# A change to a kernel

A Trainium2 kernel in raw Bass. Each change is traced through the code before it is run; then its result is given, and at the end why.

## The inputs

From the reference program:

~~~python
kernel_name = 'mk_gnn_preln_d2_gnn_r16_19786e'
_drawn_inputs = setup_inputs
def setup_inputs(seed: int=0):
    np.random.seed(seed)
    _w = jnp.asarray
    def _rec_inputs():
        import jax
        import jax.numpy as jnp
        _gk = jax.random.key(seed)
        x = -0.0001978 + 0.9998 * jax.random.normal(jax.random.fold_in(_gk, 1), (6250, 128), jnp.float32)
        _s = jax.random.randint(jax.random.fold_in(_gk, 2), (100000,), 0, 6250, jnp.int32)
        _d = jax.random.randint(jax.random.fold_in(_gk, 3), (100000,), 0, 6250, jnp.int32)
        _loop = jnp.arange(6250, dtype=jnp.int32)
        src = jnp.concatenate([_s, _d, _loop])
        dst = jnp.concatenate([_d, _s, _loop])
        _o = jnp.argsort(dst, stable=True)
        src = src[_o]
        dst = dst[_o]
        return (x, src, dst)
    x, src, dst = _rec_inputs()
    def _L0_gnn_setup():
        import jax, jax.numpy as jnp
        import numpy as np
        N_NODES = 3125
        N_EDGES = 50000
        D_MODEL = 128
        N_HEAD = 8
        key = jax.random.key(seed)
        k_e, k_x, k_q, k_k, k_v = jax.random.split(key, 5)
        bound = float(np.sqrt(6.0 / (D_MODEL + D_MODEL)))
        return {'edge_index': jax.random.randint(k_e, (2, N_EDGES), 0, N_NODES, dtype=jnp.int64), 'embeds': jax.random.normal(k_x, (N_NODES, D_MODEL), dtype=jnp.float32), 'Wq': jax.random.uniform(k_q, (D_MODEL, D_MODEL), jnp.float32, -bound, bound), 'Wk': jax.random.uniform(k_k, (D_MODEL, D_MODEL), jnp.float32, -bound, bound), 'Wv': jax.random.uniform(k_v, (D_MODEL, D_MODEL), jnp.float32, -bound, bound), 'gamma': jnp.ones((D_MODEL,), jnp.float32), 'beta': jnp.zeros((D_MODEL,), jnp.float32), 'n_head': N_HEAD}
    _L0_gnn_all = _L0_gnn_setup()
    _L0_gnn_in = {k: v for k, v in _L0_gnn_all.items() if k in ('Wq', 'Wk', 'Wv', 'gamma', 'beta')}
    del _L0_gnn_all
    def _L1_gnn_setup():
        import jax, jax.numpy as jnp
        import numpy as np
        N_NODES = 2500
        N_EDGES = 40000
        D_FEAT = 128
        key = jax.random.key(seed)
        k1, k2, k3, k4 = jax.random.split(key, 4)
        x = jax.random.normal(k1, (N_NODES, D_FEAT), dtype=jnp.float32)
        beta = jax.random.uniform(k2, (1,), dtype=jnp.float32)
        row = jax.random.randint(k3, (N_EDGES,), 0, N_NODES)
        col = (row + 1 + jax.random.randint(k4, (N_EDGES,), 0, N_NODES - 1)) % N_NODES
        edge_index = jnp.stack([row, col]).astype(jnp.int64)
        return {'x': x, 'beta': beta, 'edge_index': edge_index}
    _L1_gnn_all = _L1_gnn_setup()
    _L1_gnn_in = {k: v for k, v in _L1_gnn_all.items() if k in ('beta',)}
    del _L1_gnn_all
    return {'x': x, 'src': src, 'dst': dst, 'L0_gnn_Wq': _L0_gnn_in['Wq'], 'L0_gnn_Wk': _L0_gnn_in['Wk'], 'L0_gnn_Wv': _L0_gnn_in['Wv'], 'L0_gnn_gamma': _L0_gnn_in['gamma'], 'L0_gnn_beta': _L0_gnn_in['beta'], 'L1_gnn_beta': _L1_gnn_in['beta']}
def setup_inputs(seed=0):
    import zlib
    import numpy as np
    out = dict(_drawn_inputs(seed))
    spreads = {'L0_gnn_gamma': (1.0, 0.2), 'L0_gnn_beta': (0.0, 0.1)}
    factors = {}
    for name, (base, spread) in spreads.items():
        noise = np.random.default_rng([zlib.crc32(name.encode()), seed]).standard_normal(out[name].shape)
        drawn = base * np.exp(spread * noise) if base else spread * noise
        out[name] = jnp.asarray(drawn.astype(out[name].dtype))
    for name, factor in factors.items():
        out[name] = (out[name] * factor).astype(out[name].dtype)
    return out
~~~

## The kernel

This version passes the check below. Parts that the changes do not touch are left out, as marked.

~~~python
import concourse.bass as bass
from concourse import mybir
from contextlib import ExitStack
P = 128
N = 6250
D = 128
HEADS = 8
HD = D // HEADS
E = 206250
NBLK = (N + P - 1) // P
NPAD = NBLK * P
NBUK = NBLK + 1
TAIL = N - (NBLK - 1) * P
LASTB = NBLK - 1
STEP = 10
CHUNK = 90
SPC = CHUNK // STEP
SIGN_AT, STAGE_AT, ROWS_AT, ADDR_AT, HOT_AT, ROWI_AT = 1, 3, 5, 7, 3, 8
WHOLE_AT = (1,)
MULTIPLIED = CHUNK // STEP - len(WHOLE_AT)
TURN_AT, PROJECT_AT, MEANS_AT, SQUARES_AT = (0, 4), (2, 6), (5, 6, 7), 9
LEAD, PEEL = 2, 2
QT = 2
CSTORE = 3
NCHUNK = 18
COLS = NCHUNK * CHUNK
LASTROW = E - (P - 1) * COLS
PAD_SRC = P * NBLK
BATCH = 10
BATCHES = CHUNK // BATCH
BRING = 3
GT = 4
GE = GT * P
ROW = GT
CG = (P * CHUNK + NBUK * (ROW - 1) + ROW * P - 1) // (ROW * P)
ALL_ROWS = (E + NCHUNK * NBLK * (ROW - 1)) // ROW
GROUPS = (ALL_ROWS + NBLK * (P - 1)) // P
ROOM = GROUPS + NCHUNK * CG
NT = GT * GROUPS
PACK = 256
# ... lines 41 to 47 stand in the diff
f32 = mybir.dt.float32
bf16 = mybir.dt.bfloat16
i32 = mybir.dt.int32
ALU = mybir.AluOpType
ACT = mybir.ActivationFunctionType
AX_X = mybir.AxisListType.X
ds = bass.ds
def need(eng, semaphore, value):
    if isinstance(value, int) and value <= 0:
        return
    eng.wait_ge(semaphore, value)
class Chain:
    def __init__(self, eng, semaphore):
        self.eng, self.semaphore, self.count = eng, semaphore, 0
    def __call__(self, instruction):
        self.count += 1
        instruction.then_inc(self.semaphore, 1)
        self.eng.wait_ge(self.semaphore, self.count)
def over(ap, n):
    return ap.unsqueeze(2).broadcast_to((ap.shape[0], ap.shape[1], n))
def under(ap, n):
    return ap.unsqueeze(1).broadcast_to((ap.shape[0], n, ap.shape[1]))
def sort_and_project(nc, mem, dram, ins):
    src, dst, x, wq, wk, wv, gamma, beta, cos_beta = ins
    with ExitStack() as ctx:
        def sb(name, shape, dt=f32):
            return ctx.enter_context(nc.sbuf_tensor(name, shape, dt))
        def sem(name):
            return ctx.enter_context(nc.semaphore(name))
        iota, ident, x_sb, q_sb = mem["iota"], mem["ident"], mem["x"], mem["q"]
        h_sb = mem["h"][:, 0:NBLK * D].rearrange("p (t f) -> p t f", f=D)
        slots, loc_f, blkid, gb_sb, cb_sb = mem["slots"], mem["loc"], mem["blkid"], mem["gb"], mem["cb"]
        PS = mem["psum"]
# ... lines 81 to 96 left out
        row_no = mem["slot_words"][:, 0:CG * P].bitcast(f32)
        hot_words = mem["acc"][:, 0:3 * NBUK * CHUNK // 2].bitcast(bf16)
        hot = hot_words[:, 0:2 * NBUK * CHUNK].rearrange("p (r b c) -> p r b c", r=2, c=CHUNK)
        bucket_no = hot_words[:, 2 * NBUK * CHUNK:3 * NBUK * CHUNK].rearrange("p (b c) -> p b c", c=CHUNK)
        start = sb("start", [P, CG * P], bf16)
        iota_g = start[:, 0:2 * GROUPS].bitcast(f32)
        ge = start[:, 2 * GROUPS:3 * GROUPS]
# ... lines 104 to 127 left out
        rows = sb("rows", [NBUK, NCHUNK])
        before = sb("before", [NBUK, NCHUNK])
        first = sb("first", [NBUK, NCHUNK])
# ... lines 131 to 158 left out
        s_hot = sem("s_hot")
# ... lines 160 to 178 left out
        s_row = [sem("s_row0"), sem("s_row1")]
# ... lines 180 to 210 left out
        block = ctx.enter_context(nc.Block())
# ... lines 212 to 236 left out
        def _(sp):
# ... lines 238 to 251 left out
            sp.dma_start(cnt[:, :].rearrange("b (k j) -> b k j", j=STEP),
                         dram["counts"].rearrange("k (b j) -> b k j", j=STEP)).then_inc(s_cntb, 16)
# ... lines 254 to 258 left out
            for r in range(2):
                sp.dma_start(offrow[:, r:r + 1, :], dram["offs"][:, r:r + 1, :]).then_inc(s_row[r], 16)
            def stores(t, r):
                for half in range(2):
                    tiles = tiles_of(t, r, half)
                    if tiles:
                        s, first_tile, n = tiles
                        sp.wait_ge(s_hnow, s + 1)
                        sp.dma_start(h_sb[:, ds(first_tile, n), :], h_now[:, half, 0:n, :]).then_inc(s_hd[half], 16)
# ... lines 268 to 274 left out
            def loads(t, r):
                if not (isinstance(t, int) and t == NCHUNK // 2 - 1):
                    sp.wait_ge(s_rank, SPC * (2 * t + r) + 1)
                    sp.dma_start(offrow[:, r:r + 1, :], dram["offs"][:, ds(2 * t + r + 2, 1), :]).then_inc(s_row[r], 16)
# ... lines 279 to 288 left out
        def _(pool):
# ... lines 290 to 292 left out
            nc.gpsimd.memset(ident[:, :], 0.0).then_inc(s_pool, 1)
# ... lines 294 to 336 left out
        def _(pe):
# ... lines 338 to 340 left out
            for ch in range(NCHUNK):
                pe.wait_ge(s_hot, ch + 1)
                need(pe, s_cntrow, ch - 3)
                for m in range(SPC):
                    last = nc.tensor.matmul(cnt_ps[ch % 4], ones_b[:, :], hot[:, ch % 2, :, m * STEP:(m + 1) * STEP],
                                            start=(m == 0), stop=(m == SPC - 1))
                last.then_inc(s_cnt, 1)
            pe.wait_ge(s_gcount, 2)
            nc.tensor.matmul(base_ps, tri[0:NBUK, 0:NBUK], bk[:, 1:2], start=True, stop=True)
            nc.tensor.matmul(first_ps, tri[0:NBUK, 0:NBUK], rows[:, :], start=True, stop=True).then_inc(s_base, 1)
# ... lines 351 to 355 left out
            def rank(t, r, m):
                ch = 2 * t + r
                need(pe, s_ranked, SPC * ch + m)
                if m == 0:
                    pe.wait_ge(s_hot, NCHUNK + ch + 1)
                    pe.wait_ge(s_row[r], 16 * t + 16)
# ... lines 362 to 367 left out
            def rows_of(t, r):
# ... lines 369 to 372 left out
                for g in range(CG):
                    last = nc.tensor.matmul(row_ps[:, 3 * g:3 * g + 3], start[0:NBUK, g * P:(g + 1) * P],
                                            step_b[:, ds(ch, 1), :].rearrange("p o k -> p (o k)"),
                                            start=True, stop=True)
                last.then_inc(s_rows, 1)
            def project(tiles, half, turn):
                s, first_tile, n = tiles
                if turn:
                    pe.wait_ge(s_hnow, s + 1)
                    need(pe, s_hTc, s)
                    for k in range(n):
                        last = nc.tensor.transpose(hT_ps[:, k * P:(k + 1) * P], h_now[:, half, k, :], ident[:, :])
                    last.then_inc(s_hT, 1)
                else:
# ... lines 387 to 390 left out
                    for k in range(n):
                        last = nc.tensor.matmul(qkv_ps[k], hT[:, k * P:(k + 1) * P], w_sb[:, :], start=True, stop=True)
                    last.then_inc(s_qkv, 1)
            def chunk(t, r):
                ch, following, next_but_one = 2 * t + r, after(t, r, 1), after(t, r, 2)
                need(pe, s_stage, ch - 1)
                for b in range(BATCHES):
# ... lines 398 to 411 left out
                    for c in range(BATCH):
                        last = nc.tensor.matmul(place_ps[r], to_part[:, k, c, :], to_place[:, k, c, :],
# ... lines 414 to 426 left out
        def _(act):
# ... lines 428 to 431 left out
            def squares(a, b):
                act.wait_ge(s_mean, len(MEANS_AT))
                for t in range(a, min(b, NBLK)):
                    nc.scalar.activation(q_sb[:, t, :], x_sb[:, t, :], ACT.Square, bias=stat[:, 0, t:t + 1],
                                         accum_out=stat[:, 1, t:t + 1]).then_inc(s_sq, 1)
# ... lines 437 to 460 left out
            def chunk(t, r):
                ch, following = 2 * t + r, after(t, r, 1)
                act.wait_ge(s_pknow, ch + 1)
                for b in range(BATCHES):
                    k, q = b % BRING, BATCHES * ch + b
                    for half in range(2):
                        tiles = tiles_of(t, r, half)
                        if tiles and b == TURN_AT[half]:
# ... lines 469 to 471 left out
                            for tile in range(n):
                                last = nc.scalar.activation(
# ... lines 474 to 477 left out
                    if b not in WHOLE_AT:
                        act.wait_ge(s_equal, q + 1)
                        for c in range(BATCH):
                            last = nc.scalar.activation(to_place[:, k, c, :], is_place[:, k, :, c], ACT.Copy,
# ... lines 482 to 509 left out
        def _(dve):
# ... lines 511 to 604 left out
            def total(t, r, m):
                k, q = (SPC * r + m) % 2, SPC * (2 * t + r) + m
                dve.wait_ge(s_ranked, q + 1)
                nc.vector.reduce_sum(pos_f[:, m * STEP:(m + 1) * STEP],
                                     ranked[:, k, :].rearrange("p (c b) -> p c b", c=STEP),
                                     AX_X).then_inc(s_pos, 1)
            def row_numbers(t, r):
                dve.wait_ge(s_rows, 2 * t + r + 1)
                nc.vector.reduce_sum(row_f[:, :], row_ps.rearrange("p (g k) -> p g k", k=3), AX_X).then_inc(s_rowsread, 1)
            def split(t, r):
# ... lines 615 to 624 left out
                tt(place_b[:, r, :], pos_g[:, :], pos_s[:, :], ALU.add).then_inc(s_split, 1)
            def addresses(t, r):
                ch = 2 * t + r
                dve.wait_ge(s_rowsread, ch + 1)
                stt(row_i[:, 0, :], row_f[:, :], 0.5, rho[:, :], ALU.mult, ALU.add).then_inc(s_rowi, 1)
# ... lines 630 to 634 left out
                stt(addr[:, r, :], row_i[:, 1, :], float(ROOM), row_i[:, 2, :],
                    ALU.mult, ALU.add).then_inc(s_addr, 1)
            def chunk(t, r):
                ch, following, next_but_one = 2 * t + r, after(t, r, 1), after(t, r, 2)
                dve.wait_ge(s_split, 5 * ch + 5)
                for b in range(BATCHES):
                    k, q, col = b % BRING, BATCHES * ch + b, BATCH * b
                    dve.wait_ge(s_used, q + 1)
                    tt(is_place[:, k, :, :], under(place_b[:, r, col:col + BATCH], CG * ROW),
                       place_no[:, :, :], ALU.is_equal).then_inc(s_equal, 1)
                    if following:
                        pick(*following, b)
                    if b in WHOLE_AT:
                        dve.wait_ge(s_equal, q + 1)
                        dve.wait_ge(s_pknow, ch + 1)
                        tt(to_place[:, k, :, :].rearrange("p c n -> p n c"), is_place[:, k, :, :],
                           under(pk_now[:, r, col:col + BATCH], CG * ROW), ALU.mult).then_inc(s_whole, 1)
                    tt(to_part[:, k, :, :], over(pos_r[:, r, col:col + BATCH], P),
                       under(iota[:, :], BATCH), ALU.is_equal).then_inc(s_topart, 1)
# ... lines 654 to 679 left out
            nc.vector.tensor_copy(blkid[:, :], gid[:, :]).then_inc(s_gidread, 1)
# ... lines 681 to 688 left out
def walk(eng, step, ring, first=-2, drain=4, peel=1):
    whole = (GROUPS - ring) // ring
    for i in range(first, peel * ring):
        step(i, i % ring, i // ring)
    with eng.Fori(peel, whole) as t:
        for u in range(ring):
            step(ring * t + u, u, t)
    for i in range(ring * whole, GROUPS + drain):
        step(i, i % ring, i // ring)
def inside(g):
    return not isinstance(g, int) or 0 <= g < GROUPS
def block_of(eng, blkid, g):
    return eng.value_load(blkid[0:1, ds(g, 1)], min_val=0, max_val=LASTB)
def gather_groups(pool, ring, table, G, idx, s_idx, s_read, s_gat, s_go):
    def step(i, u, t):
# ... lines 704 to 712 left out
    walk(pool, step, ring, first=0, drain=0)
def rows_of_groups(sp, ring, row_loc, s_read, s_row, dram):
    def step(i, u, t):
        if inside(i):
            need(sp, s_read, i - ring + 1)
            sp.dma_start(row_loc[:, u % ring, :], dram["loc_rows"][ds(i, 1), :].broadcast_to((P, GE))).then_inc(s_row[u % ring], 16)
    walk(sp, step, ring, first=0, drain=0)
def layer0_edges(nc, mem, dram):
    with ExitStack() as ctx:
        def sb(name, shape, dt=f32):
            return ctx.enter_context(nc.sbuf_tensor(name, shape, dt))
        def sem(name):
            return ctx.enter_context(nc.semaphore(name))
        iota, ident, q_sb = mem["iota"], mem["ident"], mem["q"]
        slots, loc_f, blkid, acc = mem["slots"], mem["loc"], mem["blkid"], mem["acc"]
        acc = acc[:, 0:NBLK * AW0]
        part_no = mem["part_no"]
        PS = mem["psum"]
        G = sb("kv_rows", [P, RING0, GT, 2 * D])
        idx = sb("idx_ring", [P, RING0, GT], i32)
        hot = sb("hot0", [P, NEAR, GE])
        hotT = sb("hotT0", [P, NEAR, GE])
        row_loc = sb("row_loc0", [P, NEAR, GE], bf16)
        by_tile = sb("by_tile", [P, SLABS, P], bf16)
        prod = sb("prod0", [P, GE])
# ... lines 738 to 740 left out
        Q_ps = [PS[:, 512 * k:512 * k + GE] for k in range(NEAR)]
        S_ps = [PS[:, 512 * k:512 * k + AW0] for k in range(NEAR, 2 * NEAR)]
# ... lines 743 to 751 left out
        s_row = [sem(f"s_row0_{k}") for k in range(NEAR)]
        s_hot = sem("s_hot0")
        s_hotT = sem("s_hotT0")
        s_q = sem("s_q0")
        s_prod = sem("s_prod0")
# ... lines 757 to 760 left out
        s_sum = sem("s_sum0")
        s_acc = sem("s_acc0")
        block = ctx.enter_context(nc.Block())
# ... lines 764 to 767 left out
        def _(sp):
            sp.wait_ge(s_bytile, 1)
            sp.dma_start(loc_tiles[0:whole * P, :].rearrange("(k t) e -> t k e", t=P), by_tile[:, 0:whole, :]).then_inc(s_stored, 16)
            sp.wait_ge(s_bytile, 2)
            sp.dma_start(loc_tiles[whole * P:NT, :], by_tile[0:rest, whole, :]).then_inc(s_stored, 16)
            sp.wait_ge(s_stored, 32)
            rows_of_groups(sp, NEAR, row_loc, s_hotT, s_row, dram)
        @block.gpsimd
        def _(pool):
            nc.gpsimd.iota(part_no[:, :], [[0, 1]], base=0, channel_multiplier=1,
                           allow_small_or_imprecise_dtypes=True).then_inc(s_part, 1)
            gather_groups(pool, RING0, dram["kv"], G, idx, s_idx, s_vx, s_gat, s_go)
        @block.scalar
        def _(act):
            def indices(g, u):
                if inside(g):
                    nc.scalar.copy(idx[:, u, :], slots[:, ds(GT * g, GT)]).then_inc(s_idx, 1)
            for g in range(RING0):
                indices(g, g)
            act.wait_ge(s_turned, 1)
            nc.scalar.activation(by_tile[:, 0:whole, :], tile_ps[:, 0:whole, :], ACT.Copy).then_inc(s_bytile, 1)
            nc.scalar.activation(by_tile[0:rest, whole, :], tile_ps[0:rest, whole, :], ACT.Copy).then_inc(s_bytile, 1)
            def step(i, u, t):
                if inside(i):
                    v = u % NEAR
                    act.wait_ge(s_clip, i + 1)
                    need(act, s_sum, i + 1 - NEAR)
                    nc.scalar.activation(vx[:, v, :, D:AW0], clip[:, v, :].rearrange("p (j h) -> p j h", h=HEADS),
                                         ACT.Exp).then_inc(s_ex, 1)
                    indices(i + RING0, u)
            walk(act, step, RING0, first=0, drain=0)
        @block.tensor
        def _(pe):
            for k in range(SLABS):
                w = min(P, NT - k * P)
                last = nc.tensor.transpose(tile_ps[0:w, k, :], loc_f[:, k * P:k * P + w], ident[:, :])
            last.then_inc(s_turned, 1)
            pe.wait_ge(s_bytile, 2)
            def step(i, u, t):
                if inside(i + 3):
                    k = (u + 3) % NEAR
                    blk = block_of(pe, blkid, i + 3)
                    pe.wait_ge(s_hotT, i + 4)
                    need(pe, s_prod, i + 4 - NEAR)
                    for j in range(GT):
                        last = nc.tensor.matmul(Q_ps[k][:, j * P:(j + 1) * P], hotT[:, k, j * P:(j + 1) * P],
                                                q_sb[:, ds(blk, 1), :].rearrange("p o f -> p (o f)"),
                                                start=True, stop=True)
                    last.then_inc(s_q, 1)
                if inside(i - 3):
                    k = (u - 3) % NEAR
                    pe.wait_ge(s_vx, i - 2)
                    pe.wait_ge(s_hot, i - 2)
                    need(pe, s_acc, i - 2 - NEAR)
                    for j in range(GT):
                        last = nc.tensor.matmul(S_ps[k], hot[:, k, j * P:(j + 1) * P],
                                                vx[:, k, j, :], start=(j == 0), stop=(j == GT - 1))
                    last.then_inc(s_sum, 1)
            walk(pe, step, RING0, first=-3, drain=3)
        @block.vector
        def _(dve):
            nc.vector.memset(acc[:, :], 0.0).then_inc(s_zero, 1)
            dve.wait_ge(s_zero, 1)
            dve.wait_ge(s_part, 1)
            def step(i, u, t):
                if inside(i + 4):
                    k = u % NEAR
                    turn = (RING0 // NEAR) * t + u // NEAR + 1
                    dve.wait_ge(s_row[k], 16 * (turn + 1))
                    need(dve, s_q, i + 5 - NEAR)
                    nc.vector.tensor_scalar(hotT[:, k, :], row_loc[:, k, :], part_no[:, 0:1], None,
                                            ALU.is_equal).then_inc(s_hotT, 1)
                if inside(i):
                    dve.wait_ge(s_gat[u], 16 * GT * (t + 1))
                    dve.wait_ge(s_q, i + 1)
                    need(dve, s_red, i)
                    nc.vector.tensor_tensor(prod[:, :].rearrange("p (j f) -> p j f", f=D),
                                            Q_ps[u % NEAR].rearrange("p (j f) -> p j f", f=D),
                                            G[:, u, :, 0:D], ALU.mult).then_inc(s_prod, 1)
                if inside(i - 2):
# ... lines 848 to 851 left out
                    nc.vector.tensor_tensor(v[:, :, 0:D].rearrange("p j (h d) -> p j h d", d=HD),
                                            G[:, (u - 2) % RING0, :, D:2 * D].rearrange("p j (h d) -> p j h d", d=HD),
                                            v[:, :, D:AW0].unsqueeze(3).broadcast_to((P, GT, HEADS, HD)),
                                            ALU.mult).then_inc(s_vx, 1)
                if inside(i):
                    dve.wait_ge(s_prod, i + 1)
                    need(dve, s_clip, i + 1 - NEAR)
                    nc.vector.reduce_sum(att[:, u % NEAR, :],
                                         prod[:, :].rearrange("p (a d) -> p a d", d=HD), AX_X).then_inc(s_red, 1)
                if inside(i - 2):
                    nc.vector.tensor_tensor(hot[:, k, :].rearrange("p (j n) -> p j n", n=P),
                                            over(loc_f[:, ds(GT * (i - 2), GT)], P), under(iota[:, :], GT),
                                            ALU.is_equal).then_inc(s_hot, 1)
# ... lines 865 to 869 left out
                if inside(i - 5):
                    blk = block_of(dve, blkid, i - 5)
                    dve.wait_ge(s_sum, i - 4)
                    need(dve, s_acc, i - 5)
                    rows = acc[:, ds(blk * AW0, AW0)]
                    nc.vector.tensor_tensor(rows, rows, S_ps[(u - 5) % NEAR], ALU.add).then_inc(s_acc, 1)
            walk(dve, step, RING0, first=-4, drain=5)
def between_layers(nc, mem, dram):
    with ExitStack() as ctx:
        def sb(name, shape, dt=f32):
            return ctx.enter_context(nc.sbuf_tensor(name, shape, dt))
        def sem(name):
            return ctx.enter_context(nc.semaphore(name))
        x_sb, q_sb, gb, cb = mem["x"], mem["q"], mem["gb"], mem["cb"]
        h_sb = mem["h"][:, 0:NBLK * D].rearrange("p (t f) -> p t f", f=D)
        acc = mem["acc"][:, 0:NBLK * AW0].rearrange("p (t f) -> p t f", f=AW0)
        table = mem["acc"][:, 0:NBLK * TW].rearrange("p (t f) -> p t f", f=TW)
        sums = mem["h"][:, :].rearrange("p (t f) -> p t f", f=AW1)
# ... lines 888 to 899 left out
        block = ctx.enter_context(nc.Block())
        @block.sync
        def _(sp):
            sp.wait_ge(s_tab, 1)
            sp.dma_start(dram["h1"].rearrange("(t p) f -> p t f", p=P), table[:, :, :]).then_inc(s_h1, 16)
            sp.wait_ge(s_h1, 16)
        @block.scalar
        def _(act):
            for n, (centred, square) in enumerate(((q_sb, h_sb), (h_sb, q_sb), (table[:, :, 0:D], q_sb))):
                act.wait_ge(s_centred, n + 1)
                nc.scalar.activation(square[:, :, :], centred[:, :, :], ACT.Square).then_inc(s_sq, 1)
                act.wait_ge(s_var, n + 1)
                nc.scalar.activation(std[:, :], var[:, :], ACT.Sqrt).then_inc(s_std, 1)
        @block.vector
        def _(dve):
            link = Chain(dve, s_v)
            tt, ts = nc.vector.tensor_tensor, nc.vector.tensor_scalar
            def normalise(src, centred, squares, n, eps):
                link(nc.vector.reduce_sum(mean[:, :], src, AX_X))
                link(ts(mean[:, :], mean[:, :], 1.0 / D, None, ALU.mult))
                tt(centred[:, :, :], src, over(mean[:, :], D), ALU.subtract).then_inc(s_centred, 1)
                dve.wait_ge(s_sq, n)
                link(nc.vector.reduce_sum(var[:, :], squares[:, :, :], AX_X))
                ts(var[:, :], var[:, :], 1.0 / D, eps, ALU.mult, ALU.add).then_inc(s_var, 1)
                dve.wait_ge(s_std, n)
                link(nc.vector.reciprocal(rstd[:, :], std[:, :]))
            link(ts(rden[:, :, :], acc[:, :, D:AW0], 1e-8, None, ALU.add))
            link(nc.vector.reciprocal(rden[:, :, :], rden[:, :, :]))
            heads = "p t (h d) -> p t h d"
            link(tt(q_sb[:, :, :].rearrange(heads, d=HD), acc[:, :, 0:D].rearrange(heads, d=HD),
                    rden[:, :, :].unsqueeze(3).broadcast_to((P, NBLK, HEADS, HD)), ALU.mult))
            link(tt(q_sb[:, :, :], q_sb[:, :, :], h_sb[:, :, :], ALU.add))
            normalise(q_sb[:, :, :], q_sb, h_sb, 1, 1e-6)
            link(tt(q_sb[:, :, :], q_sb[:, :, :], over(rstd[:, :], D), ALU.mult))
            link(tt(q_sb[:, :, :], q_sb[:, :, :], under(gb[:, 0, :], NBLK), ALU.mult))
            link(tt(q_sb[:, :, :], q_sb[:, :, :], under(gb[:, 1, :], NBLK), ALU.add))
            link(tt(x_sb[:, :, :], x_sb[:, :, :], q_sb[:, :, :], ALU.add))
            normalise(x_sb[:, :, :], h_sb, q_sb, 2, 1e-5)
            link(tt(h_sb[:, :, :], h_sb[:, :, :], over(rstd[:, :], D), ALU.mult))
            nc.vector.memset(table[:, :, D:D + 1], 1.0)
            ts(table[:, :, 0:D], h_sb[:, :, :], 0.0, None, ALU.max).then_inc(s_centred, 1)
            dve.wait_ge(s_sq, 3)
            nc.vector.reduce_sum(var[:, :], q_sb[:, :, :], AX_X).then_inc(s_var, 1)
            dve.wait_ge(s_std, 3)
            link(ts(std[:, :], std[:, :], 1e-30, None, ALU.max))
            link(nc.vector.reciprocal(rstd[:, :], std[:, :]))
            nc.vector.tensor_copy(table[:, :, D + 1:TW], rstd[:, :].unsqueeze(2)).then_inc(s_tab, 1)
            link(ts(mean[:, :], rstd[:, :], cb[:, 0:1], None, ALU.mult))
            link(tt(q_sb[:, :, :], table[:, :, 0:D], over(mean[:, :], D), ALU.mult))
            link(ts(cb[:, 1:2], cb[:, 0:1], -1.0, None, ALU.mult))
            link(tt(cb[:, 2:3], cb[:, 0:1], cb[:, 1:2], ALU.max))
            link(ts(cb[:, 1:2], cb[:, 2:3], 1.01, 1e-3, ALU.mult, ALU.add))
            link(nc.vector.tensor_copy(sums[:, :, :], table[:, :, 0:AW1]))
            link(tt(var[:, :], var[:, :], rstd[:, :], ALU.mult))
            link(tt(var[:, :], var[:, :], mean[:, :], ALU.mult))
            link(ts(mem["top"][:, :], var[:, :], cb[:, 1:2], None, ALU.add))
def layer1_edges(nc, mem, dram):
    with ExitStack() as ctx:
        def sb(name, shape, dt=f32):
            return ctx.enter_context(nc.sbuf_tensor(name, shape, dt))
        def sem(name):
# ... lines 961 to 999 stand in the diff
        s_logit = sem("s_logit")
        s_hotl = sem("s_hotl")
        s_L = sem("s_L")
        s_gmax = sem("s_gmax")
        s_newtop = sem("s_newtop")
        s_fall = sem("s_fall")
        s_top = sem("s_top")
        s_corr = sem("s_corr")
        s_E = sem("s_E")
        s_below = sem("s_below")
        s_wgt = sem("s_wgt")
        s_hotw = sem("s_hotw")
# ... lines 1012 to 1017 stand in the diff
        @block.scalar
        def _(act):
            def indices(g, u):
                if inside(g):
                    nc.scalar.copy(idx[:, u, :], slots[:, ds(GT * g, GT)]).then_inc(s_idx, 1)
            for g in range(RING1):
                indices(g, g)
            def scaled(out, u, scale):
                for j in range(GT):
                    last = nc.scalar.activation(out[:, j * P:(j + 1) * P], hot[:, u, :, j],
# ... lines 1028 to 1164 stand in the diff
        s_v = ctx.enter_context(nc.semaphore("s_v2"))
        s_res = ctx.enter_context(nc.semaphore("s_res"))
        s_out = ctx.enter_context(nc.semaphore("s_out"))
        x_sb, q_sb = mem["x"], mem["q"]
        acc = mem["h"][:, :].rearrange("p (t f) -> p t f", f=AW1)
        half = LASTB // 2
        block = ctx.enter_context(nc.Block())
        @block.vector
        def _(dve):
            link = Chain(dve, s_v)
            sums = acc[:, :, D:AW1].rearrange("p t o -> p (t o)")
            link(nc.vector.reciprocal(den[:, :], sums))
            for a, b in ((0, half), (half, NBLK)):
                link(nc.vector.tensor_tensor(q_sb[:, a:b, :], acc[:, a:b, 0:D], over(den[:, a:b], D), ALU.mult))
                nc.vector.tensor_tensor(q_sb[:, a:b, :], q_sb[:, a:b, :], x_sb[:, a:b, :], ALU.add).then_inc(s_res, 1)
        @block.sync
        def _(sp):
            sp.wait_ge(s_res, 1)
            sp.dma_start(out[0:half * P, :].rearrange("(t p) f -> p t f", p=P), q_sb[:, 0:half, :]).then_inc(s_out, 16)
            sp.wait_ge(s_res, 2)
            sp.dma_start(out[half * P:LASTB * P, :].rearrange("(t p) f -> p t f", p=P),
                         q_sb[:, half:LASTB, :]).then_inc(s_out, 16)
            sp.dma_start(out[LASTB * P:N, :], q_sb[0:TAIL, LASTB, :]).then_inc(s_out, 16)
            sp.wait_ge(s_out, 48)
_INS = ["x", "src", "dst", "L0_gnn_Wq", "L0_gnn_Wk", "L0_gnn_Wv", "L0_gnn_gamma", "L0_gnn_beta", "L1_gnn_beta"]
def program(nc, x, src, dst, wq, wk, wv, gamma, beta, cos_beta, out):
    dram = {
# ... lines 1192 to 1194 left out
        "loc_rows": nc.dram_tensor("loc_rows", (GROUPS, GE), bf16).ap(),
# ... lines 1196 to 1198 left out
    with ExitStack() as ctx:
        def sb(name, shape, dt=f32):
            return ctx.enter_context(nc.sbuf_tensor(name, shape, dt))
        mem = {
            "iota": sb("iota", [P, P]),
            "part_no": sb("part_no", [P, 1]),
            "ident": sb("ident", [P, P]),
            "x": sb("x_sb", [P, NBLK, D]),
            "h": sb("h_sb", [P, NBLK * AW1]),
            "q": sb("q_sb", [P, NBLK, D]),
            "slot_words": sb("slot_words", [P, 2 * NT], i32),
            "blkid": sb("blkid", [1, GROUPS], i32),
            "acc": sb("acc", [P, max(NBLK * AW0, 3 * CHUNK * NBUK // 2)]),
# ... lines 1212 to 1214 left out
            "psum": ctx.enter_context(nc.psum_tensor("psum", [P, 4096], f32)),
        }
        mem["slots"] = mem["slot_words"][:, 0:NT]
        mem["loc"] = mem["slot_words"][:, NT:2 * NT].bitcast(f32)
        sort_and_project(nc, mem, dram, (src, dst, x, wq, wk, wv, gamma, beta, cos_beta))
        layer0_edges(nc, mem, dram)
        between_layers(nc, mem, dram)
        layer1_edges(nc, mem, dram)
        finish(nc, mem, out)
# ... lines 1224 to 1236 left out
~~~

## The check

Each version is built for the chip and then run in the instruction-level simulator with its race detector on. The run must end, and the outputs must be finite and agree with the reference within bounds. A version can fail by a data race, a semaphore race, a deadlock, NaN or inf, wrong values, a read of memory that it has not written, or a refusal by the build. The simulator fills memory that was never written with NaN and refuses most reads of bytes that still belong to an earlier tile.

## Change 1, to the kernel above

~~~diff
--- before.py
+++ after.py
@@ -41,7 +41,9 @@
 RING0 = 8
 NEAR = 4
 SLABS = -(-NT // P)
-RING1 = 8
+RING1 = 12
+SOON = 4
+TRIO = 3
 AW0 = D + HEADS
 AW1 = D + 1
 TW = D + 2
@@ -961,39 +963,38 @@
             return ctx.enter_context(nc.semaphore(name))
         iota, ident, q_sb = mem["iota"], mem["ident"], mem["q"]
         slots, loc_f, blkid, cb = mem["slots"], mem["loc"], mem["blkid"], mem["cb"]
+        part_no = mem["part_no"]
         acc = mem["h"]
+        hotT = mem["acc"][:, 0:RING1 * GE].rearrange("p (r e) -> p r e", e=GE)
         PS = mem["psum"]
         G = sb("h_rows", [P, RING1, GT, TW])
         idx = sb("idx_ring1", [P, RING1, GT], i32)
         loc_b = sb("loc_b", [P, NT], bf16)
         iota_j = sb("iota_j", [P, P, GT], bf16)
+        row_loc = sb("row_loc1", [P, SOON, GE], bf16)
         hot = sb("hot1", [P, RING1, P, GT], bf16)
-        ident_b = sb("ident_b", [P, P], bf16)
-        hotT = sb("hotT1", [P, RING1, GE])
         prod = sb("prod1", [P, GE])
-        cosb = sb("cosb", [P, 2, GT])
+        cosb = sb("cosb", [P, SOON, GT])
         logit = sb("logit", [P, RING1, GT])
-        hotl = sb("hotl", [P, 2, GE])
-        hotw = sb("hotw", [P, 2, GE])
+        hotl = sb("hotl", [P, TRIO, GE])
+        hotw = sb("hotw", [P, TRIO, GE])
         gmax = sb("gmax", [P, 1])
         top = mem["top"]
         newtop = sb("newtop", [P, RING1])
-        fall = sb("fall", [P, 2])
+        fall = sb("fall", [P, SOON])
         corr = sb("corr", [P, RING1])
-        below = sb("below", [P, 2, GT])
-        wgt = sb("wgt", [P, 2, GT])
-        T_ps = [PS[:, 512 * k:512 * k + GE // 2].bitcast(bf16) for k in (0, 1)]
-        Q_ps = [PS[:, 512 * k:512 * k + GE] for k in (2, 3)]
-        S_ps = [PS[:, 512 * k:512 * k + AW1] for k in (4, 5)]
-        L_ps = PS[:, 512 * 6:512 * 6 + GE]
-        E_ps = PS[:, 512 * 7:512 * 7 + GT]
+        below = sb("below", [P, SOON, GT])
+        wgt = sb("wgt", [P, SOON, GT])
+        Q_ps = [PS[:, 512 * k:512 * k + GE] for k in range(SOON)]
+        L_ps = [PS[:, 512 * k:512 * k + GE] for k in (4, 5)]
+        S_ps = [PS[:, 512 * k:512 * k + AW1] for k in (6, 7)]
+        E_ps = [PS[:, 512 * k + 256:512 * k + 256 + GT] for k in (6, 7)]
         s_idx = sem("s_idx1")
         s_gat = [sem(f"s_gat1_{k}") for k in range(RING1)]
         s_go = sem("s_go1")
-        s_identb = sem("s_identb")
+        s_row = [sem(f"s_row1_{k}") for k in range(SOON)]
         s_locb = sem("s_locb")
         s_hot = sem("s_hot1")
-        s_T = sem("s_T1")
         s_hotT = sem("s_hotT1")
         s_q = sem("s_q1")
         s_prod = sem("s_prod1")
@@ -1012,6 +1013,9 @@
         s_sum = sem("s_sum1")
         s_acc = sem("s_acc1")
         block = ctx.enter_context(nc.Block())
+        @block.sync
+        def _(sp):
+            rows_of_groups(sp, SOON, row_loc, s_hotT, s_row, dram)
         @block.gpsimd
         def _(pool):
             gather_groups(pool, RING1, dram["h1"], G, idx, s_idx, s_sum, s_gat, s_go)
@@ -1028,137 +1032,134 @@
                                                 ACT.Copy, scale=scale[:, j:j + 1])
                 return last
             def step(i, u, t):
-                if inside(i - 1):
-                    act.wait_ge(s_logit, i)
-                    need(act, s_L, i - 2)
-                    scaled(hotl[:, (u + 1) % 2, :], (u - 1) % RING1, logit[:, (u - 1) % RING1, :]).then_inc(s_hotl, 1)
-                if inside(i + 2):
-                    act.wait_ge(s_T, i + 3)
-                    need(act, s_E, i + 3 - RING1)
-                    nc.scalar.activation(hotT[:, (u + 2) % RING1, :], T_ps[u % 2], ACT.Copy).then_inc(s_hotT, 1)
-                if inside(i - 2):
-                    act.wait_ge(s_fall, i - 1)
-                    need(act, s_acc, i - 1 - RING1)
-                    w = (u - 2) % RING1
-                    nc.scalar.activation(corr[:, w:w + 1], fall[:, u % 2:u % 2 + 1], ACT.Exp).then_inc(s_corr, 1)
-                if inside(i - 3):
-                    p = (u + 1) % 2
-                    act.wait_ge(s_below, i - 2)
-                    nc.scalar.activation(wgt[:, p, :], below[:, p, :], ACT.Exp).then_inc(s_wgt, 1)
                 if inside(i):
                     act.wait_ge(s_prod, i + 1)
                     need(act, s_below, i + 1 - RING1)
-                    need(act, s_hotl, i + 1 - RING1)
-                    nc.scalar.activation(logit[:, u, :], cosb[:, u % 2, :], ACT.Identity,
+                    nc.scalar.activation(logit[:, u, :], cosb[:, u % SOON, :], ACT.Identity,
                                          bias=cb[:, 1:2]).then_inc(s_logit, 1)
                     indices(i + RING1, u)
-                if inside(i - 3):
-                    act.wait_ge(s_wgt, i - 2)
-                    need(act, s_sum, i - 4)
-                    scaled(hotw[:, p, :], (u - 3) % RING1, wgt[:, p, :]).then_inc(s_hotw, 1)
-            walk(act, step, RING1, drain=3, peel=2)
+                if inside(i - 7):
+                    k = (u - 7) % SOON
+                    act.wait_ge(s_below, i - 6)
+                    nc.scalar.activation(wgt[:, k, :], below[:, k, :], ACT.Exp).then_inc(s_wgt, 1)
+                if inside(i - 1):
+                    act.wait_ge(s_logit, i)
+                    act.wait_ge(s_hot, i)
+                    need(act, s_L, i - TRIO)
+                    scaled(hotl[:, (u - 1) % TRIO, :], (u - 1) % RING1,
+                           logit[:, (u - 1) % RING1, :]).then_inc(s_hotl, 1)
+                if inside(i - 7):
+                    act.wait_ge(s_wgt, i - 6)
+                    need(act, s_sum, i - 6 - TRIO)
+                    scaled(hotw[:, (u - 7) % TRIO, :], (u - 7) % RING1, wgt[:, k, :]).then_inc(s_hotw, 1)
+                if inside(i - 5):
+                    act.wait_ge(s_fall, i - 4)
+                    nc.scalar.activation(corr[:, (u - 5) % RING1:(u - 5) % RING1 + 1],
+                                         fall[:, (u - 5) % SOON:(u - 5) % SOON + 1], ACT.Exp).then_inc(s_corr, 1)
+            walk(act, step, RING1, first=0, drain=7)
         @block.tensor
         def _(pe):
-            pe.wait_ge(s_identb, 1)
             def step(i, u, t):
-                if inside(i + 1):
-                    blk = block_of(pe, blkid, i + 1)
-                    pe.wait_ge(s_hotT, i + 2)
-                    need(pe, s_prod, i)
+                if inside(i + 3):
+                    k = (u + 3) % SOON
+                    blk = block_of(pe, blkid, i + 3)
+                    pe.wait_ge(s_hotT, i + 4)
+                    need(pe, s_prod, i + 4 - SOON)
                     for j in range(GT):
-                        last = nc.tensor.matmul(Q_ps[(u + 1) % 2][:, j * P:(j + 1) * P],
-                                                hotT[:, (u + 1) % RING1, j * P:(j + 1) * P],
+                        last = nc.tensor.matmul(Q_ps[k][:, j * P:(j + 1) * P],
+                                                hotT[:, (u + 3) % RING1, j * P:(j + 1) * P],
                                                 q_sb[:, ds(blk, 1), :].rearrange("p o f -> p (o f)"),
                                                 start=True, stop=True)
                     last.then_inc(s_q, 1)
-                if inside(i - 1):
-                    pe.wait_ge(s_hotl, i)
-                    need(pe, s_gmax, i - 1)
+                if inside(i - 2):
+                    pe.wait_ge(s_hotl, i - 1)
+                    need(pe, s_gmax, i - 3)
                     for j in range(GT):
-                        last = nc.tensor.transpose(L_ps[:, j * P:(j + 1) * P],
-                                                   hotl[:, (u + 1) % 2, j * P:(j + 1) * P], ident[:, :])
+                        last = nc.tensor.transpose(L_ps[u % 2][:, j * P:(j + 1) * P],
+                                                   hotl[:, (u - 2) % TRIO, j * P:(j + 1) * P], ident[:, :])
                     last.then_inc(s_L, 1)
-                if inside(i + 2):
-                    pe.wait_ge(s_hot, i + 3)
-                    need(pe, s_hotT, i + 1)
+                if inside(i - 5):
+                    n = (u - 5) % RING1
+                    pe.wait_ge(s_newtop, i - 4)
+                    need(pe, s_below, i - 6)
+                    need(pe, s_acc, i - 9)
                     for j in range(GT):
-                        last = nc.tensor.transpose(T_ps[u % 2][:, j * P:(j + 1) * P],
-                                                   hot[:, (u + 2) % RING1, :, j], ident_b[:, :])
-                    last.then_inc(s_T, 1)
-                if inside(i - 2):
-                    pe.wait_ge(s_newtop, i - 1)
-                    need(pe, s_below, i - 2)
+                        last = nc.tensor.matmul(E_ps[u % 2][:, j:j + 1], hotT[:, n, j * P:(j + 1) * P],
+                                                newtop[:, n:n + 1], start=True, stop=True)
+                    last.then_inc(s_E, 1)
+                if inside(i - 8):
+                    pe.wait_ge(s_hotw, i - 7)
+                    need(pe, s_below, i - 6)
+                    need(pe, s_acc, i - 9)
                     for j in range(GT):
-                        last = nc.tensor.matmul(E_ps[:, j:j + 1], hotT[:, (u - 2) % RING1, j * P:(j + 1) * P],
-                                                newtop[:, (u - 2) % RING1:(u - 2) % RING1 + 1],
-                                                start=True, stop=True)
-                    last.then_inc(s_E, 1)
-                if inside(i - 4):
-                    pe.wait_ge(s_hotw, i - 3)
-                    need(pe, s_acc, i - 5)
-                    for j in range(GT):
-                        last = nc.tensor.matmul(S_ps[u % 2], hotw[:, u % 2, j * P:(j + 1) * P],
-                                                G[:, (u - 4) % RING1, j, 0:AW1],
+                        last = nc.tensor.matmul(S_ps[u % 2], hotw[:, (u - 8) % TRIO, j * P:(j + 1) * P],
+                                                G[:, (u - 8) % RING1, j, 0:AW1],
                                                 start=(j == 0), stop=(j == GT - 1))
                     last.then_inc(s_sum, 1)
-            walk(pe, step, RING1, drain=4)
+            walk(pe, step, RING1, first=-3, drain=8)
         @block.vector
         def _(dve):
-            nc.vector.tensor_copy(ident_b[:, :], ident[:, :]).then_inc(s_identb, 1)
             nc.vector.tensor_copy(loc_b[:, :], loc_f[:, :]).then_inc(s_locb, 1)
             nc.vector.tensor_copy(iota_j[:, :, :], over(iota[:, :], GT)).then_inc(s_locb, 1)
             dve.wait_ge(s_locb, 2)
             def step(i, u, t):
-                if inside(i - 2):
-                    blk = block_of(dve, blkid, i - 2)
-                    w = (u - 2) % RING1
-                    v = u % 2
+                if inside(i - 4):
+                    blk = block_of(dve, blkid, i - 4)
+                    w = (u - 4) % RING1
+                    v = (u - 4) % SOON
                     old, new = top[:, ds(blk, 1)], newtop[:, w:w + 1]
-                if inside(i + 2):
-                    need(dve, s_hotw, i + 3 - RING1)
-                    need(dve, s_T, i + 3 - RING1)
-                    nc.vector.tensor_tensor(hot[:, (u + 2) % RING1, :, :], under(loc_b[:, ds(GT * (i + 2), GT)], P),
-                                            iota_j[:, :, :], ALU.is_equal).then_inc(s_hot, 1)
-                if inside(i - 2):
-                    dve.wait_ge(s_L, i - 1)
-                    nc.vector.reduce_max(gmax[:, :], L_ps, AX_X).then_inc(s_gmax, 1)
+                if inside(i - 10):
+                    n = (u - 10) % RING1
+                    blk10 = block_of(dve, blkid, i - 10)
+                    dve.wait_ge(s_sum, i - 9)
+                    dve.wait_ge(s_corr, i - 9)
+                    need(dve, s_acc, i - 10)
+                    rows = acc[:, ds(blk10 * AW1, AW1)]
+                    nc.vector.scalar_tensor_tensor(rows, rows, corr[:, n:n + 1], S_ps[u % 2],
+                                                   ALU.mult, ALU.add).then_inc(s_acc, 1)
+                if inside(i - 7):
+                    k = (u - 7) % SOON
+                    dve.wait_ge(s_E, i - 6)
+                    need(dve, s_wgt, i - 6 - SOON)
+                    nc.vector.tensor_tensor(below[:, k, :], logit[:, (u - 7) % RING1, :], E_ps[u % 2],
+                                            ALU.subtract).then_inc(s_below, 1)
+                if inside(i - 4):
+                    dve.wait_ge(s_L, i - 3)
+                    nc.vector.reduce_max(gmax[:, :], L_ps[u % 2], AX_X).then_inc(s_gmax, 1)
                 if inside(i):
                     dve.wait_ge(s_gat[u], 16 * GT * (t + 1))
                     dve.wait_ge(s_q, i + 1)
-                    need(dve, s_logit, i - 1)
+                    need(dve, s_logit, i + 1 - SOON)
                     need(dve, s_prod, i)
                     for j in range(GT):
-                        last = nc.vector.scalar_tensor_tensor(prod[:, j * P:(j + 1) * P], Q_ps[u % 2][:, j * P:(j + 1) * P],
+                        last = nc.vector.scalar_tensor_tensor(prod[:, j * P:(j + 1) * P],
+                                                              Q_ps[u % SOON][:, j * P:(j + 1) * P],
                                                               G[:, u, j, D + 1:TW], G[:, u, j, 0:D], ALU.mult,
-                                                              ALU.mult, accum_out=cosb[:, u % 2, j:j + 1])
+                                                              ALU.mult, accum_out=cosb[:, u % SOON, j:j + 1])
                     last.then_inc(s_prod, 1)
-                if inside(i - 2):
-                    dve.wait_ge(s_gmax, i - 1)
-                    need(dve, s_top, i - 2)
-                    need(dve, s_E, i - 1 - RING1)
+                if inside(i - 4):
+                    dve.wait_ge(s_gmax, i - 3)
+                    need(dve, s_top, i - 4)
                     nc.vector.tensor_tensor(new, old, gmax[:, :], ALU.max).then_inc(s_newtop, 1)
-                if inside(i - 2):
-                    dve.wait_ge(s_newtop, i - 1)
-                    need(dve, s_corr, i - 3)
+                if inside(i):
+                    need(dve, s_hotw, i + 1 - RING1)
+                    nc.vector.tensor_tensor(hot[:, u, :, :], under(loc_b[:, ds(GT * i, GT)], P),
+                                            iota_j[:, :, :], ALU.is_equal).then_inc(s_hot, 1)
+                if inside(i - 4):
+                    dve.wait_ge(s_newtop, i - 3)
+                    need(dve, s_corr, i - 3 - SOON)
                     nc.vector.tensor_tensor(fall[:, v:v + 1], old, new, ALU.subtract).then_inc(s_fall, 1)
-                if inside(i - 3):
-                    dve.wait_ge(s_E, i - 2)
-                    need(dve, s_wgt, i - 4)
-                    nc.vector.tensor_tensor(below[:, (u + 1) % 2, :], logit[:, (u - 3) % RING1, :], E_ps,
-                                            ALU.subtract).then_inc(s_below, 1)
-                if inside(i - 2):
-                    dve.wait_ge(s_fall, i - 1)
+                if inside(i + 4):
+                    k = u % SOON
+                    turn = (RING1 // SOON) * t + u // SOON + 1
+                    dve.wait_ge(s_row[k], 16 * (turn + 1))
+                    need(dve, s_E, i + 5 - RING1)
+                    nc.vector.tensor_scalar(hotT[:, (u + 4) % RING1, :], row_loc[:, k, :], part_no[:, 0:1], None,
+                                            ALU.is_equal).then_inc(s_hotT, 1)
+                if inside(i - 4):
+                    dve.wait_ge(s_fall, i - 3)
                     nc.vector.tensor_tensor(old, old, new, ALU.max).then_inc(s_top, 1)
-                if inside(i - 5):
-                    blk5 = block_of(dve, blkid, i - 5)
-                    dve.wait_ge(s_sum, i - 4)
-                    dve.wait_ge(s_corr, i - 4)
-                    need(dve, s_acc, i - 5)
-                    rows = acc[:, ds(blk5 * AW1, AW1)]
-                    w5 = (u - 5) % RING1
-                    nc.vector.scalar_tensor_tensor(rows, rows, corr[:, w5:w5 + 1], S_ps[(u + 1) % 2],
-                                                   ALU.mult, ALU.add).then_inc(s_acc, 1)
-            walk(dve, step, RING1, drain=5, peel=2)
+            walk(dve, step, RING1, first=-4, drain=10)
 def finish(nc, mem, out):
     with ExitStack() as ctx:
         den = ctx.enter_context(nc.sbuf_tensor("den", [P, NBLK], f32))
~~~

### Trace

**Step 1. The diff, hunk by hunk.**
- Constants: `RING1` goes 8 to 12, with new `SOON = 4` and `TRIO = 3`.
- Buffers: `hotT` moves into `mem["acc"]`. `row_loc` is new and `ident_b` goes. `cosb`, `fall`, `below`, `wgt` get 4 slots; `hotl`, `hotw` get 3.
- PSUM: Q uses banks 0-3, L uses 4-5, and S (columns 0:129) and E (columns 256:260) share 6-7.
- Semaphores: `s_row[4]` is added; `s_identb` and `s_T` are removed.
- Sync: a new `rows_of_groups` stream fills `row_loc`.
- Scalar: reordered; the T copy goes; wgt/hotw at lag 7, corr at lag 5; drain 7.
- Tensor: Q lead 3, L lag 2, E lag 5, S lag 8; first -3, drain 8.
- Vector: hotT lead 4, newtop lag 4, below lag 7, acc lag 10; first -4, drain 10.

**Step 2. Sizes and trip counts.**
`NBLK` = 49 and `NBUK` = 50. `CG` = 12181 // 512 = 23. `ALL_ROWS` = 208896 // 4 = 52224. `GROUPS` = (52224 + 49·127) // 128 = 58447 // 128 = 456, so `NT` = 1824. `walk` with ring 12 has `whole` = 444 // 12 = 37: a Python prologue up to 11, a loop over i = 12..443, then a Python tail from 444 to 455 + drain. Since 12 divides by 4, 3 and 2, every `u % SOON`, `u % TRIO` and `u % 2` agrees with i.

**Step 3. Does hotT fit in `mem["acc"]`, and is that memory free?**
It needs 12·512 = 6144 words; acc has max(6664, 6750) = 6750. Its last use is `table`, stored under `s_h1` with `sp.wait_ge(s_h1, 16)` and copied to `sums` by a linked copy. Layer 1 accumulates in `mem["h"]`. Free. The new tiles are about 61 KB beside about 121 KB persistent, well below 208 KiB.

**Step 4. The row stream.**
Slot i % 4 is refilled after `need(sp, s_read, i - ring + 1)`, which says hotT(i-4) is finished. Vector at i = -4: u = 8, t = -1, turn = -3 + 2 + 1 = 0, waits for 16. At i = 12: turn = 3 + 0 + 1 = 4, waits for 80, which is the fifth load of slot 0, group 16. `part_no` and `loc_rows` are written in layer 0. The operand forms equal layer 0's `tensor_scalar`. Sound.

**Step 5. Ring reuse.**
- hotT(i+4) overwrites group i-8; `need(dve, s_E, i + 5 - RING1)` is s_E ≥ i-7, covering E(i-8).
- hot(i) overwrites i-12; `need(dve, s_hotw, i + 1 - RING1)` covers hotw(i-12).
- hotl(i-1) replaces i-4 under s_L ≥ i-3; hotw(i-7) replaces i-10 under s_sum ≥ i-9.
- cosb, fall and below wait for logit(i-4), corr(i-8) and wgt(i-11) respectively, the old occupants.
- The removed corr wait on `s_acc`: corr(g) waits for fall(g), issued after acc(g-6), which itself waited for s_acc ≥ g-6. acc(g-12) is therefore complete.
- The removed newtop wait on `s_E`: below(i-7) has already waited for s_E ≥ i-6 in the same step, later than E(i-16).
- The single `gmax` is rewritten after the previous step's fall waited on `s_newtop`.

**Step 6. Do E and S collide in banks 6-7?**
The Trainium skill's PSUM page says two engines on one bank and quadrant at once raise an error, even at disjoint columns. At tensor step i both E(i-5) and S(i-8) go to bank 6 + i % 2. Earlier readers there are below(i-7) and acc(i-10); the waits s_below ≥ i-6 and s_acc ≥ i-9 cover both. Could below(i-5) read E while S(i-8) is still being written? It runs at vector step i+2, after acc(i-8), whose `dve.wait_ge(s_sum, i - 9)` there is s_sum ≥ i-7, so S(i-8) is finished. The same page says `start` clears written bits and not data; E is complete by then, and S's four matmuls are not interleaved with E. No collision.

**Step 7. Steady-state waiting.**
Vector step i needs S(i-10), E(i-7) and L(i-4), all from tensor step i-2, and Q(i) from step i-3. Tensor step i-2 needs vector items no later than step i-2: below(i-9), acc(i-12), hotT(i+1), newtop(i-7), prod(i-3), gmax(i-6). It also needs scalar step i-3, which needs vector steps up to i-3. No cycle in the middle. The inner lines of `gather_groups` are left out and are not judged.

**Step 8. The start.**
Tensor i = -3 waits for s_hotT ≥ 1, given by vector i = -4. Non-positive `need` values are skipped by `value <= 0`. At tensor i = 8, S(0) waits for s_hotw ≥ 1 and s_below ≥ 2: below(1) is at vector step 8 and needs E(1) from tensor step 6. It goes through.

**Step 9. The tail: are all wait values reachable?**
`s_below` gets one increment per group under vector's `if inside(i - 7)`, a total of 456, the last at vector step 462.
Tensor's E block: `need(pe, s_below, i - 6)` under `inside(i - 5)` has last i = 460, value 454. Reachable.
Tensor's S block: the guard is `inside(i - 8)`, and drain=8 runs i up to 463.
- i = 461: value 455, below(454) at vector step 461. Reachable.
- i = 462: value 456, below(455) at vector step 462, needing E(455) from tensor step 460. Reachable; acc(452) before it needs S(452) from tensor step 460.
- i = 463: i-8 = 455 is inside, so the wait is issued with value 457. `need` skips only values ≤ 0, so it waits for s_below ≥ 457.

Does anything else increment `s_below`? The only `.then_inc(s_below, 1)` is the subtract of vector's below block. At vector steps 463-465, `inside(i - 7)` tests 456 and above, which is false. The count stays at 456.

**Step 10. Consequence.**
The tensor engine stops before S(455). `s_sum` stays at 455. Vector step 465 waits for `s_sum` ≥ 456 in `acc` of group 455 and stops too, so the block never ends. Other tail waits are in range: hotw at 463 asks 456 of 456, s_acc asks 454, and scalar at 462 asks s_below ≥ 456.

**Step 11. Weighing.**
Slots, banks and memory ownership hold in the printed lines. One fault stands: tensor step 463 asks for a 457th increment of a semaphore that gets 456. It depends on no schedule and leaves a hang at the end of layer 1. Forecast: the run does not end.

Verdict before the run: it deadlocks (chance of passing: 3 in 100).

### Result

The version deadlocked.

~~~text
DeadlockException: Deadlock detected!
simulate(): machine quiescent with 5 timeline(s) still parked — deadlock:
  The program has branches, so an instruction said to be still to come may never run.
  Core 0: PE is stuck at I-10092 (EventSemaphore, just before kernel.py:1095): s_below (Sem235) is 456 and must be >= 457. Everything found on this core that adds to it has run; DVE I-12294 (TensorTensor, kernel.py:1124) is the last in program order.
  Core 0: PL is stuck at I-12366 (EventSemaphore, just after kernel.py:712): barrier_Pool_Activation_PE_DVE_SP_gather (Sem96) is 2 and must be >= 4. PE I-12359 (Drain, just after kernel.py:1095) would add 1, but comes 6 instructions after I-10092, where PE is stuck; 5 more instructions would add to it.
  Core 0: ACT is stuck at I-12358 (EventSemaphore, just after kernel.py:1031): barrier_Pool_Activation_PE_DVE_SP_release (Sem97) is 0 and must be >= 1. PL I-12367 (EventSemaphore) would add 4, but comes 1 instruction after I-12366, where PL is stuck; 1 more instruction would add to it.
  Core 0: DVE is stuck at I-12344 (EventSemaphore, just before kernel.py:1118): s_sum1 (Sem238) is 455 and must be >= 456. PE I-10096 (Matmult, kernel.py:1095) would add 1, but comes 4 instructions after I-10092, where PE is stuck.
  Core 0: SP is stuck at I-12364 (EventSemaphore, just before kernel.py:1184): barrier_Pool_Activation_PE_DVE_SP_release (Sem97) is 0 and must be >= 1. PL I-12367 (EventSemaphore) would add 4, but comes 1 instruction after I-12366, where PL is stuck; 1 more instruction would add to it.
~~~

## Trying a fix

Step 9 found this fault: PE's stop on `s_below` at 456 against 457 is tensor step 463, group 455, where `i - 6` names a nonexistent group 456. DVE's 455 against 456 on `s_sum1` follows, as step 10 says. The wait must apply only while group i-7 exists.

~~~diff
--- before.py
+++ after.py
@@ -1090,5 +1090,6 @@
                 if inside(i - 8):
                     pe.wait_ge(s_hotw, i - 7)
-                    need(pe, s_below, i - 6)
+                    if inside(i - 7):
+                        need(pe, s_below, i - 6)
                     need(pe, s_acc, i - 9)
                     for j in range(GT):
~~~

The new guard drops only the wait at tensor step 463. Step 462 has already waited for all 456 increments of `s_below`, so no read of E remains beside S(455). Every other step keeps its wait, and no space or count changes. The remaining tail waits on `s_hotw`, `s_acc`, `s_sum` and `s_corr` are within 456. The remaining risk is a fault hidden in S(455), the last accumulation or the later value comparison. Chance of passing: 91 in 100.

The patched version passed the check.

The patched version passed, so the run ends and the last S and accumulation meet no race; the version was not run on a chip. The patch cures the fault: it removes one wait that nothing could satisfy and keeps those at i = 461 and 462, past the E block's last trip, where only the S block's own wait holds back a write to a bank still read. It gives up no overlap and no part of the change.

## Why change 1 failed

A wait must not ask for more than all the increments its semaphore gets. This rule follows from the code. Before the change E had bank 7 to itself and S used banks 4 and 5, so the S block had no wait on `s_below`; sharing banks 6 and 7 brought it in. The Trainium skill's page on debugging hangs lists unsatisfiable semaphore waits as a cause of kernel hangs, so a chip would hang too (not run).

The trace in hindsight. The forecast before the result was right. Step 9 decided it, and step 10's follow-on is also in the message. The result confirms that the run reaches the last group without an earlier stop, which bears out steps 7 and 8. The patched version passes with only this wait altered, so the slot reuse of step 5 and the shared banks of step 6 hold under the checker. The left-out body of `gather_groups` was set aside openly and played no part.

To carry over. When a wait guarded by one lag is given a value that follows a shorter lag, compute it at the last guarded trip of the drain and compare it with the semaphore's total increments; a helper that skips values at or below zero protects only the start.
